# A change to a kernel

A Trainium2 kernel in Tile for eight cores. Each change is traced through the code before it is run; then its result is given, and at the end why.

## The inputs

From the reference program:

~~~python
kernel_name = 'mk_sandwich_d2_jaxref_r4_734202'
~~~

The reference program's inputs, by name, type and shape, before any split over the cores:

~~~text
L0_attn_x: bfloat16 [4, 1024, 256]
L0_attn_Wq: bfloat16 [256, 256]
L0_attn_Wk: bfloat16 [256, 256]
L0_attn_Wv: bfloat16 [256, 256]
L0_ffn_theta: bfloat16 [256, 256]
L0_ffn_phi: bfloat16 [256, 256]
L0_ffn_theta_noise: bfloat16 [256, 256]
L0_ffn_phi_noise: bfloat16 [256, 256]
L1_attn_w_qkv: bfloat16 [3, 16, 16, 256]
L1_attn_w_o: bfloat16 [256, 256]
L1_ffn_w1_w: bfloat16 [1024, 256]
L1_ffn_w1_s: bfloat16 [1024]
L1_ffn_w2_w: bfloat16 [1024, 256]
L1_ffn_w2_s: bfloat16 [1024]
L1_ffn_h1_w: bfloat16 [1024, 1024]
L1_ffn_h1_s: bfloat16 [1024]
L1_ffn_h2_w: bfloat16 [1024, 1024]
L1_ffn_h2_s: bfloat16 [1024]
L1_ffn_w3_w: bfloat16 [256, 1024]
L1_ffn_w3_s: bfloat16 [256]
~~~

## The kernel

This version passes the check below.

~~~python
import math
from contextlib import ExitStack
import ml_dtypes
import numpy as np
import concourse.bass as bass
import concourse.tile as tile
from concourse import mybir
BF = mybir.dt.bfloat16
F32 = mybir.dt.float32
ACT = mybir.ActivationFunctionType
ALU = mybir.AluOpType
AX = mybir.AxisListType
GROUPS = [list(range(8))]
LAG = 3
EPS = 1e-5
ALL8 = ("core_a", "core_b", "hbm")
def input_shard_spec():
    return {
        "L0_attn_x": (("core_a", "core_b"), None, None),
        "L1_ffn_w1_w": (ALL8, None),
        "L1_ffn_w2_w": (ALL8, None),
        "L1_ffn_h1_w": (ALL8, None),
        "L1_ffn_h2_w": (ALL8, None),
        "L1_ffn_w3_w": (None, ALL8),
        "L1_ffn_w1_s": (ALL8,),
        "L1_ffn_w2_s": (ALL8,),
        "L1_ffn_h1_s": (ALL8,),
        "L1_ffn_h2_s": (ALL8,),
    }
def const_table():
    t = np.zeros((2, 128, 192), np.float32)
    i = np.arange(128)
    q = np.arange(64)
    for j in range(2):
        ok = (i[None, :] <= i[:, None]) if j == 1 else (i[None, :] < i[:, None])
        t[j, :, 0:128] = np.where(ok, 0.0, -1e30)
        t[j, 0:64, 128:192] = q[:, None] <= q[None, :]
        t[j, 64:128, 128:192] = (q[:, None] <= q[None, :]) if j == 1 else (q[:, None] < q[None, :])
    return t.astype(ml_dtypes.bfloat16)
def static_table():
    t = np.zeros((128, 264), np.float32)
    i = np.arange(128)
    t[:, 0:128] = np.eye(128)
    t[:, 128:256] = np.where(i[None, :] <= i[:, None], 0.0, -1e30)
    t[:, 256:264] = i[:, None] // 16 == np.arange(8)[None, :]
    return t.astype(ml_dtypes.bfloat16)
def kernel(tc, ins, outs):
    nc = tc.nc
    out = outs[0]
    V, S, P, G, D = nc.vector, nc.scalar, nc.tensor, nc.gpsimd, nc.sync
    with (
        tc.sbuf_pool(name="cst", bufs=1) as cst,
        tc.sbuf_pool(name="wk", bufs=2) as wk,
        tc.psum_pool(name="ps", bufs=1) as ps,
    ):
        def psA(shape, dt=F32, name="pa"):
            return ps.tile(shape, dt, name=name, tag="pa", bufs=3)
        def psS(shape, dt=F32, name="pS"):
            return ps.tile(shape, dt, name=name, tag="pS", bufs=2)
        def copy(eng, out, in_):
            (eng.copy if eng is S else eng.tensor_copy)(out=out, in_=in_)
        jd = D.partition_id() % 2
        pid_v = V.partition_id()
        jv = pid_v % 2
        jp = P.partition_id() % 2
        jg = G.partition_id() % 2
        ctab = nc.inline_tensor(const_table(), name="ctab")
        stab = nc.inline_tensor(static_table(), name="stab")
        xb = cst.tile([128, 4, 2, 256], BF, name="xb", tag="g0")
        x_src = ins["L0_attn_x"][0].rearrange("(w p two) d -> p w two d", p=128, two=2)
        CS = cst.tile([128, 264], BF, name="CS")
        for w in range(2):
            D.dma_start(out=xb[:, 2 * w:2 * w + 2], in_=x_src[:, 2 * w:2 * w + 2])
            if w == 0:
                D.dma_start(out=CS[:], in_=stab[:])
        ang = [cst.tile([128, 2, 512], BF, name=f"ang{n}") for n in range(2)]
        D.dma_start(out=ang[1][:, 0], in_=ins["L0_ffn_phi"].rearrange("(b p) d -> p b d", p=128))
        D.dma_start(out=ang[1][:, 1], in_=ins["L0_ffn_phi_noise"].rearrange("(b p) d -> p b d", p=128))
        C = cst.tile([128, 192], BF, name="C")
        D.dma_start(out=C[:], in_=ctab[bass.ds(jd, 1)].rearrange("o p c -> (o p) c"))
        ident = CS[:, 0:128]
        mbias = [CS[:, 128:256], C[:, 0:128]]
        hmask = CS[:, 256:264]
        mask01 = C[:, 128:192]
        def load(nm, src, shape, eng, dt=BF):
            t = cst.tile(shape, dt, name=nm)
            eng.dma_start(out=t[:], in_=src)
            return t
        e0 = cst.tile([128, 4096], BF, name="e0", tag="hs1")
        e1 = cst.tile([128, 4096], BF, name="e1", tag="hs0")
        wqk_n = e1[:, 0:1024].rearrange("p (n b d) -> p n b d", n=2, b=2)
        S.dma_start(out=wqk_n[:, 0], in_=ins["L0_attn_Wq"].rearrange("(b p) d -> p b d", p=128))
        S.dma_start(out=wqk_n[:, 1], in_=ins["L0_attn_Wk"].rearrange("(b p) d -> p b d", p=128))
        S.dma_start(out=ang[0][:, 0], in_=ins["L0_ffn_theta"].rearrange("(b p) d -> p b d", p=128))
        S.dma_start(out=ang[0][:, 1], in_=ins["L0_ffn_theta_noise"].rearrange("(b p) d -> p b d", p=128))
        wv_n = load("wv_n", ins["L0_attn_Wv"].rearrange("(b p) d -> p b d", p=128), [128, 2, 256], S)
        wqkv_n = e1[:, 2048:3584].rearrange("p (b m) -> p b m", b=6)
        D.dma_start(out=wqkv_n, in_=ins["L1_attn_w_qkv"].rearrange("q h k m -> (q h k) m").rearrange("(b p) m -> p b m", p=128))
        wo_n = load("wo_n", ins["L1_attn_w_o"].rearrange("(b p) d -> p b d", p=128), [128, 2, 256], D)
        w12_n = cst.tile([128, 2, 256], BF, name="w12_n")
        D.dma_start(out=w12_n[:, 0], in_=ins["L1_ffn_w1_w"][:])
        D.dma_start(out=w12_n[:, 1], in_=ins["L1_ffn_w2_w"][:])
        h_n = cst.tile([128, 2, 1024], BF, name="h_n", tag="g1")
        D.dma_start(out=h_n[:, 0], in_=ins["L1_ffn_h1_w"][:])
        D.dma_start(out=h_n[:, 1], in_=ins["L1_ffn_h2_w"][:])
        sc_b = cst.tile([128, 6], BF, name="sc_b")
        D.dma_start(out=sc_b[:, 4:6], in_=ins["L1_ffn_w3_s"].rearrange("(b p) -> p b", p=128))
        w3_n = load("w3_n", ins["L1_ffn_w3_w"].rearrange("(b p) i -> p b i", p=128), [128, 2, 128], D)
        for n, k in enumerate(["w1_s", "w2_s", "h1_s", "h2_s"]):
            D.dma_start(out=sc_b[:, n:n + 1], in_=ins["L1_ffn_" + k].rearrange("(p b) -> p b", b=1))
        epsb = cst.tile([128, 1], F32, name="epsb")
        V.memset(epsb[:], EPS)
        floor = cst.tile([128, 1], F32, name="floor")
        V.memset(floor[:], 2.0 ** -60)
        csT = cst.tile([128, 2, 512], BF, name="csT")
        MAGIC = 12582912.0
        bia = cst.tile([128, 2], F32, name="bia")
        G.memset(bia[:, 0:1], 0.25)
        G.memset(bia[:, 1:2], MAGIC)
        S.preload_act_table_set("silu_and_others")
        def mean_var(src, mv):
            st = wk.tile([128, 6], F32, name="st", tag="st", bufs=8)
            V.bn_stats(out=st[:], in_=src)
            V.bn_aggr(out=mv, in_=st[:])
        def rstd_of(var, n, eps=True):
            r = wk.tile([128, n], F32, name="rstd", tag="rstd", bufs=8)
            S.activation(out=r[:], in_=var, func=ACT.Ln, bias=epsb[:] if eps else 0.0)
            S.activation(out=r[:], in_=r[:], func=ACT.Exp, scale=-0.5)
            return r
        def rstd_newton(var, n, eps=True, between=lambda n: None):
            v, y, t = (wk.tile([128, n], F32, name="nw" + c, tag="nw" + c, bufs=4) for c in "vyt")
            if eps:
                V.tensor_scalar(out=v[:], in0=var, scalar1=EPS, scalar2=None, op0=ALU.add)
                var = v[:]
            between(0)
            V.tensor_scalar(out=t[:].bitcast(mybir.dt.int32), in0=var.bitcast(mybir.dt.int32), scalar1=1, scalar2=None, op0=ALU.arith_shift_right)
            between(1)
            V.tensor_scalar(out=y[:].bitcast(mybir.dt.int32), in0=t[:].bitcast(mybir.dt.int32), scalar1=-1, scalar2=0x5F3759DF, op0=ALU.mult, op1=ALU.add)
            for i in range(2):
                between(2 + 3 * i)
                V.scalar_tensor_tensor(out=t[:], in0=y[:], scalar=-0.5, in1=y[:], op0=ALU.mult, op1=ALU.mult)
                between(3 + 3 * i)
                V.tensor_tensor(out=t[:], in0=t[:], in1=var, op=ALU.mult)
                between(4 + 3 * i)
                V.scalar_tensor_tensor(out=y[:], in0=t[:], scalar=1.5, in1=y[:], op0=ALU.add, op1=ALU.mult)
            return y
        def transpose_group(blocks, dst, eng):
            pt = psA([128, len(blocks), 128], BF, name="wtp")
            for i, b in enumerate(blocks):
                P.transpose(out=pt[:, i], in_=b, identity=ident)
            copy(eng, dst, pt[:])
        wqkT = e1[:, 1024:2048].rearrange("p (n b d) -> p n b d", n=2, b=2)
        A = cst.tile([128, 2, 256], BF, name="A")
        xn = e0[:, 0:2048].rearrange("p (w s d) -> p w s d", s=2, w=4)
        xnT = e0[:, 2048:4096].rearrange("p (k s q) -> p k s q", k=2, s=2)
        GT = cst.tile([128, 2, 512], BF, name="GT")
        xo = cst.tile([128, 4, 256], BF, name="xo")
        mv0 = [cst.tile([128, 4, 2], F32, name=f"mv0{h}") for h in range(2)]
        ta, tu = ([wk.tile([128, 512], F32, name=f"ang_{c}", tag="f2k", bufs=4) for _ in range(2)] for c in "au")
        def stat(hf, i):
            mean_var(xb[:, 2 * hf + i // 2, i % 2], mv0[hf][:, i])
        def norm(hf, r0):
            for i in range(4):
                V.tensor_scalar(out=xn[:, 2 * hf + i // 2, i % 2], in0=xb[:, 2 * hf + i // 2, i % 2],
                                scalar1=mv0[hf][:, i, 0:1], scalar2=r0[:, i:i + 1], op0=ALU.subtract, op1=ALU.mult)
        def xpose(hf):
            for s in range(2):
                transpose_group([xn[:, 2 * hf + w, s, 128 * k:128 * (k + 1)] for k in range(2) for w in range(2)],
                                xnT[:, :, s, 256 * hf:256 * hf + 256].rearrange("p k (w q) -> p k w q", w=2), S)
        def turns(n):
            S.activation(out=ta[n][:], in_=ta[n][:], func=ACT.Identity, scale=1.0 / (2 * math.pi), bias=bia[:, 0:1] if n == 0 else 0.0)
            S.activation(out=tu[n][:], in_=ta[n][:], func=ACT.Identity, bias=bia[:, 1:2])
        def gram(hf):
            for jb in range(2):
                pG = psA([128, 256], name="pG")
                for ib in range(2):
                    P.matmul(out=pG[:], lhsT=A[:, ib, 128 * jb:128 * (jb + 1)],
                             rhs=xnT[:, ib, bass.ds(jp, 1), 256 * hf:256 * (hf + 1)].rearrange("p o q -> p (o q)"), start=ib == 0, stop=ib == 1)
                copy(S if jb else V, GT[:, jb, 256 * hf:256 * (hf + 1)], pG[:])
        ET = mybir.EngineType
        with tc.manual_schedule(engines={ET.Activation, ET.Pool, ET.DVE, ET.PE}):
            for n in range(2):
                transpose_group([wqk_n[:, n, ib, 128 * db:128 * (db + 1)] for db in range(2) for ib in range(2)],
                                wqkT[:, n].rearrange("p a (b q) -> p (a b) q", b=2), S)
            for n in range(2):
                G.tensor_tensor(out=ta[n][:], in0=ang[n][:, 0], in1=ang[n][:, 1], op=ALU.add)
            G.tensor_copy(out=xo[:], in_=xb[:, :, bass.ds(jg, 1)].rearrange("p w o d -> p w (o d)"))
            for i in range(4):
                stat(0, i)
            r0 = rstd_newton(mv0[0][:, :, 1], 4, between=lambda n: stat(1, n // 2) if n % 2 == 0 and n < 8 else None)
            for ib in range(2):
                pA = psA([128, 256])
                for db in range(2):
                    P.matmul(out=pA[:], lhsT=wqkT[:, 0, db, 128 * ib:128 * (ib + 1)], rhs=wqkT[:, 1, db], start=db == 0, stop=db == 1)
                S.mul(out=A[:, ib], in_=pA[:], mul=1.0 / 16)
            turns(0)
            norm(0, r0)
            xpose(0)
            r1 = rstd_newton(mv0[1][:, :, 1], 4)
            norm(1, r1)
            turns(1)
            xpose(1)
            for n in range(2):
                V.scalar_tensor_tensor(out=ta[n][:], in0=tu[n][:], scalar=-MAGIC, in1=ta[n][:], op0=ALU.add, op1=ALU.subtract)
            S.activation(out=tu[0][:], in_=ta[0][:], func=ACT.Sin, scale=-6.283185)
            sin1 = S.activation(out=csT[:, :, 256:512], in_=ta[1][:].rearrange("p (b o) -> p b o", b=2), func=ACT.Sin, scale=-6.283185)
            G.tensor_scalar(out=csT[:, :, 0:256], in0=tu[0][:].rearrange("p (b o) -> p b o", b=2), scalar1=-1.0, scalar2=None, op0=ALU.add)
            S.preload_act_table_set("natural_log_exp_and_others")
            gram(0)
            gram(1)
            last_of = {e: [i for i in nc.cur_bb.bb.instructions if i.engine == e][-1] for e in (ET.Activation, ET.Pool, ET.DVE, ET.PE)}
        def centre(dst, src, eng, nm):
            for b in range(2):
                mv = cst.tile([128, 2], F32, name=f"cm_{nm}{b}")
                mean_var(src[b], mv[:])
                eng.tensor_scalar(out=dst[b], in0=src[b], scalar1=mv[:, 0:1], scalar2=None, op0=ALU.subtract)
        def post_ln(src, res, dst, var_extra=None, rstd=rstd_of, evac=False):
            mv = wk.tile([128, 2], F32, name="mv", tag="mv", bufs=8)
            mean_var(src, mv[:])
            if evac:
                e = wk.tile([128, 256], F32, name="evac", tag="z", bufs=3)
                S.copy(out=e[:], in_=src)
                src = e[:]
            if var_extra is not None:
                V.tensor_tensor(out=mv[:, 1:2], in0=mv[:, 1:2], in1=var_extra, op=ALU.add)
            r = rstd(mv[:, 1:2], 1, eps=var_extra is None)
            V.scalar_tensor_tensor(out=dst, in0=src, scalar=r[:], in1=res, op0=ALU.mult, op1=ALU.add)
        def pre_norm_T(x, dst, eng, rstd=rstd_of):
            mv = wk.tile([128, 2], F32, name="mvp", tag="mv", bufs=8)
            mean_var(x, mv[:])
            r = rstd(mv[:, 1:2], 1)
            xnb = wk.tile([128, 256], BF, name="xnb", tag="xnb", bufs=3)
            V.tensor_scalar(out=xnb[:], in0=x, scalar1=mv[:, 0:1], scalar2=r[:], op0=ALU.subtract, op1=ALU.mult)
            transpose_group([xnb[:, 128 * k:128 * (k + 1)] for k in range(2)], dst, eng)
        x2 = [cst.tile([128, 256], F32, name=f"x2_{t}") for t in range(4)]
        x2kv = [cst.tile([128, 2, 2, 2, 64], BF, name=f"x2kv{t}") for t in range(4)]
        xs = [cst.tile([128, 2, 128], BF, name=f"xs{t}") for t in range(4)]
        xall = [cst.tile([128, 8, 256], BF, name=f"xall{t}") for t in range(4)]
        def layer0(t):
            nk = 128 * (t + 1)
            sp = psS([128, 2, 512])
            for s in range(2):
                for k in range(2):
                    P.matmul(out=sp[:, s, 0:nk], lhsT=GT[:, k, 128 * t:128 * (t + 1)], rhs=xnT[:, k, s, 0:nk], start=k == 0, stop=k == 1)
                    if k == 0:
                        P.matmul(out=sp[:, s, nk - 128:nk], lhsT=ident, rhs=mbias[s], start=False, stop=False, skip_group_check=True)
            nm = wk.tile([128, 1], F32, name="nm", bufs=4)
            V.tensor_reduce(out=nm[:], in_=sp[:, :, 0:nk], axis=AX.XY, op=ALU.max, negate=True)
            yield
            pr = wk.tile([128, 2, 512], BF, name="pr")
            sm = wk.tile([128, 1], F32, name="sm", bufs=4)
            with tc.issue_after(sin1.ins):
                S.activation(out=pr[:, :, 0:nk], in_=sp[:, :, 0:nk], func=ACT.Exp, bias=nm[:], accum_out=sm[:])
            yield
            prT = wk.tile([128, 2, 4, 128], BF, name="prT")
            pt = psA([128, 2, 4, 128], BF, name="prt")
            for s in range(2):
                for w in range(t + 1):
                    P.transpose(out=pt[:, s, w], in_=pr[:, s, 128 * w:128 * (w + 1)], identity=ident)
            for s in range(2):
                copy(V if s else S, prT[:, s, 0:t + 1], pt[:, s, 0:t + 1])
            yield
            U = wk.tile([128, 2, 128], BF, name="U")
            pu = psA([128, 2, 128], name="pu")
            for db in range(2):
                for s in range(2):
                    for w in range(t + 1):
                        P.matmul(out=pu[:, db], lhsT=xn[:, w, s, 128 * db:128 * (db + 1)], rhs=prT[:, s, w],
                                 start=(s == 0 and w == 0), stop=(s == 1 and w == t))
            copy(S, U[:], pu[:])
            yield
            py = ps.tile([128, 256], F32, name="py", tag="pa", bufs=3)
            for db in range(2):
                P.matmul(out=py[:], lhsT=U[:, db], rhs=wv[:, db], start=db == 0, stop=db == 1)
            se = wk.tile([128, 1], F32, name="se", bufs=4)
            V.tensor_scalar(out=se[:], in0=sm[:], scalar1=sm[:], scalar2=EPS, op0=ALU.mult, op1=ALU.mult)
            x1 = wk.tile([128, 256], F32, name="x1", bufs=4)
            post_ln(py[:], xo[:, t], x1[:], var_extra=se[:], evac=True)
            yield
            x1T = wk.tile([128, 2, 128], BF, name="x1T", bufs=2)
            pre_norm_T(x1[:], x1T[:], S)
            yield
            pf = psS([128, 512], name="pf")
            for k in range(2):
                P.matmul(out=pf[:], lhsT=x1T[:, k], rhs=csT[:, k], start=k == 0, stop=k == 1)
            sq = wk.tile([128, 512], F32, name="sq", tag="f2k", bufs=4)
            S.activation(out=sq[:], in_=pf[:], func=ACT.Square)
            z = wk.tile([128, 256], F32, name="z", tag="z", bufs=3)
            G.tensor_tensor(out=z[:], in0=sq[:, 0:256], in1=sq[:, 256:512], op=ALU.add)
            S.activation(out=z[:], in_=z[:], func=ACT.Ln, bias=floor[:])
            S.activation(out=z[:], in_=z[:], func=ACT.Exp, scale=0.5)
            yield
            mv = wk.tile([128, 2], F32, name="mvz", tag="mv", bufs=8)
            mean_var(z[:], mv[:])
            r = rstd_of(mv[:, 1:2], 1)
            x2s = wk.tile([128, 256], F32, name="x2s", bufs=3)
            V.scalar_tensor_tensor(out=x2s[:], in0=z[:], scalar=r[:], in1=x1[:], op0=ALU.mult, op1=ALU.add)
            sh = wk.tile([128, 1], F32, name="sh", bufs=4)
            G.tensor_tensor(out=sh[:], in0=mv[:, 0:1], in1=r[:], op=ALU.mult)
            G.tensor_scalar(out=x2[t][:], in0=x2s[:], scalar1=sh[:], scalar2=None, op0=ALU.subtract)
            yield
            pre_norm_T(x2s[:], xs[t][:], S)
            with tc.collective(replica_groups=GROUPS, shared_outs=[xall[t][:]], sems=1, stream=f"xc{t}") as cc:
                inc = cc.remote_dma_broadcast_einops(
                    xall[t][:], xs[t][:].rearrange("p k q -> p (k q)"), remote_sem=cc.sems[0], repeat="R p f -> S p R f")
                cc.wait_inc(cc.sems[0], inc, acquire=[xall[t][:]])
            V.tensor_copy(out=x2kv[t][:, :, :, 0], in_=xs[t][:].rearrange("p k (b q) -> p k b q", b=2))
            yield
            V.tensor_copy(out=x2kv[t][:, :, :, 1],
                          in_=xall[t][:].rearrange("p (a j) f -> p a j f", j=2)[:, bass.ds(pid_v // 2, 1), bass.ds(1 - jv, 1)].rearrange("p a j (k b q) -> p (a j k) b q", k=2, b=2))
            yield
        wqkvT = cst.tile([128, 2, 768], BF, name="wqkvT")
        woT = cst.tile([128, 2, 256], BF, name="woT")
        wo_c = cst.tile([128, 2, 256], BF, name="wo_c")
        send = cst.tile([128, 22, 128], BF, name="send")
        wall = cst.tile([128, 8, 22, 128], BF, name="wall")
        w3_s = cst.tile([128, 2, 128], BF, name="w3_s")
        w3_c = cst.tile([128, 2, 128], BF, name="w3_c")
        def wtp(blocks, dst, eng):
            pt = ps.tile([128, len(blocks), 128], BF, name="wtp2", tag="acc", bufs=1)
            for i, b in enumerate(blocks):
                P.transpose(out=pt[:, i], in_=b, identity=ident)
            copy(eng, dst, pt[:])
        scf = cst.tile([128, 6], F32, name="scf")
        def weights():
            V.tensor_copy(out=scf[:], in_=sc_b[:])
            V.tensor_scalar(out=w12_n[:, 0], in0=w12_n[:, 0], scalar1=scf[:, 0:1], scalar2=None, op0=ALU.mult)
            V.tensor_scalar(out=w12_n[:, 1], in0=w12_n[:, 1], scalar1=scf[:, 1:2], scalar2=0.5, op0=ALU.mult, op1=ALU.mult)
            for n in range(2):
                V.tensor_scalar(out=h_n[:, n], in0=h_n[:, n], scalar1=scf[:, 2 + n:3 + n], scalar2=None, op0=ALU.mult)
            for k in range(2):
                wtp([wqkv_n[:, b, 128 * k:128 * (k + 1)] for b in range(6)], wqkvT[:, k].rearrange("p (b q) -> p b q", b=6), S if k else V)
                yield
            wtp([wo_n[:, b, 128 * k:128 * (k + 1)] for k in range(2) for b in range(2)],
                wo_c[:].rearrange("p k (b q) -> p (k b) q", b=2), S)
            centre([woT[:, b] for b in range(2)], [wo_c[:, b] for b in range(2)], G, "wo")
            yield
            wtp([w12_n[:, n, 128 * k:128 * (k + 1)] for n in range(2) for k in range(2)], send[:, 0:4], V)
            yield
            for n in range(2):
                wtp([h_n[:, n, 128 * k:128 * (k + 1)] for k in range(8)], send[:, 4 + 8 * n:12 + 8 * n], V if n else S)
                yield
            for b in range(2):
                S.activation(out=w3_s[:, b], in_=w3_n[:, b], func=ACT.Copy, scale=scf[:, 4 + b:5 + b])
            wtp([w3_s[:, b] for b in range(2)], w3_c[:], S)
            mv3 = cst.tile([128, 2], F32, name="mv3")
            mean_var(w3_c[:].rearrange("p b q -> p (b q)"), mv3[:])
            G.tensor_scalar(out=send[:, 20:22], in0=w3_c[:], scalar1=mv3[:, 0:1], scalar2=None, op0=ALU.subtract)
            yield
        late = tc.issue_after(last_of[ET.Pool])
        late.__enter__()
        hm = cst.tile([128, 8, 128], BF, name="hm")
        G.tensor_copy(out=hm[:], in_=hmask.unsqueeze(2).to_broadcast([128, 8, 128]))
        peh = [cst.tile([128, 8, 128], BF, name=f"peh{n}") for n in range(2)]
        for n in range(2):
            G.memset(peh[n][:], 0.0)
        kT = [cst.tile([128, 2, 2, 128], BF, name=f"kT{t}") for t in range(4)]
        va = [cst.tile([128, 2, 16, 17], BF, name=f"va{t}") for t in range(4)]
        for t in range(4):
            G.memset(va[t][:], 1.0)
        late.__exit__(None, None, None)
        x3 = [cst.tile([128, 256], F32, name=f"x3_{t}") for t in range(4)]
        x3T = [cst.tile([128, 2, 256], BF, name=f"x3T{t}") for t in range(2)]
        qms = {}
        last_exp = [None]
        def qkv_q(t):
            pq = psA([128, 2, 128], name="pq")
            for T in range(2):
                for k in range(2):
                    P.matmul(out=pq[:, T], lhsT=wqkvT[:, k, 128 * T:128 * (T + 1)], rhs=xs[t][:, k], start=k == 0, stop=k == 1)
            qs = wk.tile([128, 2, 128], BF, name="qs")
            V.tensor_scalar(out=qs[:], in0=pq[:], scalar1=0.25, scalar2=None, op0=ALU.mult)
            qms[t] = qm = wk.tile([128, 2, 8, 128], BF, name="qm")
            for T in range(2):
                (V if t < 2 else G).tensor_tensor(out=qm[:, T], in0=hm[:], in1=qs[:, T].unsqueeze(1).to_broadcast([128, 8, 128]), op=ALU.mult)
        def qkv_kv(t):
            e = S if t < 2 else V
            pk = psA([128, 2, 256], name="pk")
            for T in range(2):
                for k in range(2):
                    P.matmul(out=pk[:, T], lhsT=wqkvT[:, k, 256 + 128 * T:256 + 128 * (T + 1)],
                             rhs=x2kv[t][:, k].rearrange("p b s q -> p (b s q)"), start=k == 0, stop=k == 1)
            copy(e, kT[t][:].rearrange("p T b q -> p T (b q)"), pk[:])
            pv = psA([128, 2, 256], name="pv")
            for b in range(2):
                for k in range(2):
                    P.matmul(out=pv[:, b], lhsT=x2kv[t][:, k, b].rearrange("p s q -> p (s q)"), rhs=wqkvT[:, k, 512:768], start=k == 0, stop=k == 1)
            copy(e, va[t][:, :, :, 0:16], pv[:].rearrange("p b (h c) -> p b h c", c=16))
        def attend(t, acc, hooks):
            qm = qms[t]
            units = [(kb, T) for kb in range(2 * t + 2) for T in range(2)]
            pend = []
            def scores(kb, T):
                half = kb == 2 * t + 1
                q0 = 64 if half else 0
                sp = psS([128, 8, 128], name="sp")
                for g in range(2):
                    P.matmul(out=sp[:, 4 * g:4 * g + 4, q0:128], lhsT=kT[kb // 2][:, T, kb % 2],
                             rhs=qm[:, T, 4 * g:4 * g + 4, q0:128], start=True, stop=True)
                pe = peh[T] if half else wk.tile([128, 8, 128], BF, name="pe", bufs=4)
                last_exp[0] = S.activation(out=pe[:, :, q0:128], in_=sp[:, :, q0:128], func=ACT.Exp)
                if kb >= 2 * t:
                    V.tensor_tensor(out=pe[:, :, q0:q0 + 64], in0=pe[:, :, q0:q0 + 64],
                                    in1=mask01.unsqueeze(1).to_broadcast([128, 8, 64]), op=ALU.mult)
                return pe
            def values(kb, T, pe):
                for h in range(8):
                    P.matmul(out=acc[:, 8 * T + h], lhsT=pe[:, h], rhs=va[kb // 2][:, kb % 2, 8 * T + h],
                             start=kb == 0 and T == 0 and h == 0, stop=kb == 2 * t + 1, skip_group_check=True)
            for n, (kb, T) in enumerate(units):
                pend.append((kb, T, scores(kb, T)))
                if len(pend) > 1:
                    values(*pend.pop(0))
                if n in hooks:
                    hooks[n]()
                yield
            values(*pend.pop(0))
        def finish_a(t, acc):
            rc = wk.tile([128, 16], F32, name="rc")
            V.reciprocal(out=rc[:], in_=acc[:, :, 16])
            at = wk.tile([128, 16, 16], BF, name="at")
            V.tensor_tensor(out=at[:], in0=acc[:, :, 0:16], in1=rc[:].unsqueeze(2).to_broadcast([128, 16, 16]), op=ALU.mult)
            return at[:].rearrange("p h c -> p (h c)")
        def finish_b(t, atf, rstd=rstd_of):
            aT = wk.tile([128, 2, 128], BF, name="aT")
            transpose_group([atf[:, 128 * k:128 * (k + 1)] for k in range(2)], aT[:], V)
            po = psA([128, 256], name="po")
            for k in range(2):
                P.matmul(out=po[:], lhsT=aT[:, k], rhs=woT[:, k], start=k == 0, stop=k == 1)
            post_ln(po[:], x2[t][:], x3[t][:], rstd=rstd)
        def finish_c(t, rstd=rstd_of):
            pre_norm_T(x3[t][:], x3T[t // 2][:, :, 128 * (t % 2):128 * (t % 2) + 128], V, rstd=rstd)
        hs = [cst.tile([128, 8, 512], BF, name=f"h{n}", tag=f"hs{n % 2}") for n in range(1, 3)]
        hs.insert(0, None)
        def gate(rs, t0, t1, busy=False):
            n, m = 128 * (t1 - t0), len(rs)
            c0, q0 = 128 * t0, 128 * (t0 % 2)
            if busy:
                pp = [psA([128, m, n], name=f"p{i}") for i in (1, 2)]
            else:
                p12 = psS([128, 2, 512], name="p12")
                pp = [p12[:, i, 0:m * n].rearrange("p (m n) -> p m n", m=m) for i in range(2)]
            for i in range(2):
                for j, r in enumerate(rs):
                    for k in range(2):
                        P.matmul(out=pp[i][:, j], lhsT=wall[:, r, 2 * i + k], rhs=x3T[t0 // 2][:, k, q0:q0 + n], start=k == 0, stop=k == 1)
            a = wk.tile([128, m, n], F32, name="th", tag="f2k", bufs=4)
            S.activation(out=a[:], in_=pp[0][:], func=ACT.Tanh, scale=0.5)
            V.scalar_tensor_tensor(out=a[:], in0=a[:], scalar=1.0, in1=pp[0][:], op0=ALU.add, op1=ALU.mult)
            V.tensor_tensor(out=hs[0][:, rs[0]:rs[0] + m, c0:c0 + n], in0=pp[1][:], in1=a[:], op=ALU.mult)
        def hidden(n, rs, t0, t1):
            w, m = 128 * (t1 - t0), len(rs)
            c0 = 128 * t0
            ph = psS([128, m, w], name="ph")
            for j, r in enumerate(rs):
                for k in range(8):
                    P.matmul(out=ph[:, j], lhsT=wall[:, r, 4 + 8 * n + k], rhs=hs[n][:, k, c0:c0 + w], start=k == 0, stop=k == 7)
            return S.activation(out=hs[n + 1][:, rs[0]:rs[0] + m, c0:c0 + w], in_=ph[:], func=ACT.Gelu)
        def groups(n):
            return [list(range(i, i + n)) for i in range(0, 8, n)]
        N = rstd_newton
        tail = []
        def attn_main():
            qkv_q(0)
            qkv_q(1)
            qkv_kv(0)
            qkv_kv(1)
            yield
            prev = None
            for t in range(4):
                acc = ps.tile([128, 16, 17], F32, name="acc", tag="acc", bufs=1)
                hooks = {}
                if t == 1:
                    hooks[4] = lambda: (qkv_q(2), qkv_kv(2))
                if t == 2:
                    hooks[1] = lambda: (qkv_q(3), qkv_kv(3))
                if t:
                    b = 1 if t == 3 else 3
                    hooks[b] = lambda t=t, a=prev: finish_b(t - 1, a, rstd=N)
                    hooks[b + 2] = lambda t=t: finish_c(t - 1, rstd=N)
                if t == 3:
                    hs[0] = cst.tile([128, 8, 512], BF, name="h0", tag="hs0")
                    for i, rs in enumerate(groups(2)):
                        hooks[6 + 2 * i] = lambda rs=rs: gate(rs, 0, 2, busy=True)
                yield from attend(t, acc, hooks)
                prev = finish_a(t, acc)
            tail.append(prev)
        with ExitStack() as st:
            for i in last_of.values():
                st.enter_context(tc.issue_after(i))
            wv = cst.tile([128, 2, 256], BF, name="wv")
            centre([wv[:, b] for b in range(2)], [wv_n[:, b] for b in range(2)], G, "wv")
            wgen, agen = weights(), attn_main()
            first, second = [[layer0(t) for t in p] for p in ((0, 1), (2, 3))]
            n = 0
            while first or second:
                for g in first + (second if n >= LAG else []):
                    if next(g, g) is g:
                        (first if g in first else second).remove(g)
                n += 1
                if n <= 2 or n > 7:
                    next(wgen, None)
                if not first:
                    for _ in range(4):
                        next(agen)
            for _ in wgen:
                pass
        last_send = [i for i in nc.cur_bb.bb.instructions if 'RemoteDMA' in type(i).__name__ and i.engine == ET.Pool][-1]
        with tc.issue_after(last_send), tc.collective(replica_groups=GROUPS, shared_outs=[wall[:]], sems=1, stream="wc") as cc:
            inc = cc.remote_dma_broadcast_einops(
                wall[:].rearrange("p r b q -> p r (b q)"), send[:].rearrange("p b q -> p (b q)"), remote_sem=cc.sems[0], repeat="R p f -> S p R f")
            cc.wait_inc(cc.sems[0], inc, acquire=[wall[:]])
        for _ in agen:
            pass
        with tc.issue_after(last_exp[0].ins):
            S.preload_act_table_set("gelu_and_others")
        for i, rs in enumerate(groups(4)):
            gate(rs, 2, 3)
            if i == 0:
                finish_b(3, tail[0], rstd=N)
                finish_c(3, rstd=N)
        for rs in groups(2):
            hidden(0, rs, 0, 2)
        for rs in groups(4):
            gate(rs, 3, 4)
        for rs in groups(2):
            hidden(0, rs, 2, 4)
        gat = [cst.tile([128, 8, 256], BF, name=f"gat{t}", tag=f"g{t}") for t in range(4)]
        def last(t, rstd):
            pf = ps.tile([128, 256], F32, name="pf3", tag="acc", bufs=1)
            for k in range(8):
                P.matmul(out=pf[:], lhsT=hs[2][:, k, 128 * t:128 * (t + 1)], rhs=wall[:, k, 20:22].rearrange("p b q -> p (b q)"), start=k == 0, stop=k == 7)
            o = wk.tile([128, 256], BF, name="o", bufs=4)
            post_ln(pf[:], x3[t][:], o[:], rstd=rstd)
            with tc.collective(replica_groups=GROUPS, shared_outs=[gat[t][:]], sems=1, stream=f"gc{t}") as cc:
                inc = cc.remote_dma_broadcast_einops(gat[t][:], o[:], remote_sem=cc.sems[0], repeat="R p f -> S p R f")
                cc.wait_inc(cc.sems[0], inc, acquire=[gat[t][:]])
            dst = out.rearrange("b (w p two) d -> w p b two d", p=128, two=2)[t]
            (D if t % 2 == 0 else S).dma_start(out=dst, in_=gat[t][:].rearrange("p (b two) d -> p b two d", two=2))
        todo = []
        for t0, t1 in ((0, 2), (2, 3), (3, 4)):
            for i, rs in enumerate(groups(2 // (t1 - t0) * 2 if t1 - t0 == 1 else 2)):
                g = hidden(1, rs, t0, t1)
                if i == 0:
                    for t in todo:
                        last(t, rstd_newton)
            todo = range(t0, t1)
        with tc.issue_after(g.ins):
            S.preload_act_table_set("natural_log_exp_and_others")
        last(3, rstd_of)
~~~

## The check

Each version is built for the chip and then run in the instruction-level simulator with its race detector on. The run must end, and the outputs must be finite and agree with the reference within bounds. A version can fail by a data race, a semaphore race, a deadlock, NaN or inf, wrong values, a read of memory that it has not written, or a refusal by the build. The simulator fills memory that was never written with NaN and refuses most reads of bytes that still belong to an earlier tile. Tile gives a tile its slot at its first write; tiles of one tag take their slots in the order in which the code first writes them, while other ready work may be reordered; a deadlock over slots is found when the kernel is built.

## Change 1, to the kernel above

~~~diff
--- before.py
+++ after.py
@@ -178,6 +178,7 @@
                              rhs=xnT[:, ib, bass.ds(jp, 1), 256 * hf:256 * (hf + 1)].rearrange("p o q -> p (o q)"), start=ib == 0, stop=ib == 1)
                 copy(S if jb else V, GT[:, jb, 256 * hf:256 * (hf + 1)], pG[:])
         ET = mybir.EngineType
+        dummy = cst.tile([128, 2], F32, name="dummy")
         with tc.manual_schedule(engines={ET.Activation, ET.Pool, ET.DVE, ET.PE}):
             for n in range(2):
                 transpose_group([wqk_n[:, n, ib, 128 * db:128 * (db + 1)] for db in range(2) for ib in range(2)],
@@ -185,6 +186,7 @@
             for n in range(2):
                 G.tensor_tensor(out=ta[n][:], in0=ang[n][:, 0], in1=ang[n][:, 1], op=ALU.add)
             G.tensor_copy(out=xo[:], in_=xb[:, :, bass.ds(jg, 1)].rearrange("p w o d -> p w (o d)"))
+            V.memset(dummy[:, bass.ds(jv, 1)], 0.0)
             for i in range(4):
                 stat(0, i)
             r0 = rstd_newton(mv0[0][:, :, 1], 4, between=lambda n: stat(1, n // 2) if n % 2 == 0 and n < 8 else None)
@@ -488,6 +490,7 @@
         with ExitStack() as st:
             for i in last_of.values():
                 st.enter_context(tc.issue_after(i))
+            st.enter_context(tc.manual_schedule(engines={ET.DVE}))
             wv = cst.tile([128, 2, 256], BF, name="wv")
             centre([wv[:, b] for b in range(2)], [wv_n[:, b] for b in range(2)], G, "wv")
             wgen, agen = weights(), attn_main()
~~~

### Trace

1. The diff, hunk by hunk.
 - Hunk 1 allocates `dummy`, [128, 2] F32, pool `cst`, own tag, 8 bytes per partition.
 - Hunk 2 adds `V.memset(dummy[:, bass.ds(jv, 1)], 0.0)` inside the first manual block, between the G copy into `xo` and the `stat(0, i)` loop.
 - Hunk 3 enters `tc.manual_schedule(engines={ET.DVE})` on the `ExitStack`, so it covers `centre(wv)`, the whole `while first or second` loop and `for _ in wgen`. It touches no shape, but fixes the DVE order there to code order. PE, Activation and Pool stay free.

2. Does the memset hold? `jv = pid_v % 2` is 0 or 1 and is held on V, the engine that issues the memset. Column 0 or 1 of 2 is inside the tile, fp32 at a 4-byte offset is aligned, and SBUF is legal for VectorE. Nothing reads `dummy`, so the unwritten column is never met. Its DVE neighbours (`epsb`/`floor` memsets or `bn_stats`) share no bytes with it. Harmless.

3. Hunk 3: can DVE code order block on a slot? A fixed order is dangerous where a DVE instruction waits for a slot whose release is a later DVE instruction. The candidate is tag `acc`, `bufs=1`, with two users inside the block: `wtp` (`name="wtp2", tag="acc", bufs=1`) and `attn_main` (`acc = ps.tile([128, 16, 17], ..., tag="acc", bufs=1)`). Which comes first in code needs the loop run by hand.

4. `layer0` yields ten times: after `nm`, `sm`, `prT`, `U`, `x1`, `x1T`, `z`, `x2`, and the two `x2kv` copies. Its eleventh `next` ends it. Trip 1 (n=0) advances `first` once; trip 11 removes both of its generators, and `not first` holds from there. `second` starts at n=3, trip 4, and ends in trip 14.

5. `weights` yields seven times: wqkv k=0, wqkv k=1, wo, w12, h1, h2, w3. `n <= 2 or n > 7`, tested after `n += 1`, advances it on trips 1, 2, 8, 9, 10, 11, 12. So the h2 block runs in trip 11 and the w3 block in trip 12, each ahead of that trip's `next(agen)` calls.

6. `agen` gets four calls per trip from trip 11. Call 1: the qkv work for t=0 and 1. Call 2: t=0, unit 0, scores only, since `len(pend) > 1` is false. Call 3: unit 1, then `values(0, 0, pe)`, whose matmul first writes acc(0). Call 4: unit 2 and `values(0, 1, pe)`. Trip 11 ends with acc(0) written and still open: four units exist for t=0 (kb 0..1, T 0..1). In trip 12, call 5 does unit 3, and call 6 does the last `values` and `finish_a(0, acc)`.

7. Between them, at the start of trip 12's generator work, the w3 block runs `wtp([w3_s[:, b] for b in range(2)], w3_c[:], S)`. Its `wtp2` tile is first written after acc(0) in code, so it takes the single `acc` slot only after acc(0) is released. That release needs every reader of acc(0): `V.reciprocal(out=rc[:], in_=acc[:, :, 16])` and the `V.tensor_tensor` into `at`.

8. What does DVE do in between? The w3 block goes on to `mean_var(w3_c[...], mv3[:])`, a `V.bn_stats` on `w3_c`. `w3_c` is written by the S copy out of `wtp2`. In DVE code order this `bn_stats` stands ahead of the `reciprocal` of call 6. The chain is: reciprocal behind bn_stats, bn_stats on the S copy, the copy on the transposes, the transposes on the slot, and the slot on the reciprocal. That is a cycle.

9. Could another line break it? PE being free does not help, because tiles of one tag are first written in code order, so `wtp2` cannot go ahead of acc(0). Before the change the scheduler could put the reciprocal ahead of `bn_stats`; the new context removes exactly that. The Trainium skill's PSUM page says only TensorE, VectorE and ScalarE reach PSUM, and both readers of acc(0) are written on V, so no other engine performs them.

10. Earlier `wtp` calls, with V copies on trips 1, 9 and 11, precede acc(0) in code and close without a cycle.

11. Weighing: the memset is clean. The DVE order closes a slot cycle on acc(0) and the w3 transpose, whatever the timing of the other engines. A slot deadlock is found when the kernel is built, ahead of any run. The forecast is a deadlock.

Verdict before the run: it deadlocks (chance of passing: 4 in 100).

### Result

The version deadlocked.

~~~text
concourse.bass_interp.DeadlockException: Deadlock detected!
Tile wtp2_927 (needed by I-928, InstMatmult from kernel.py::324) is waiting for a slot of tag 'acc' of pool 'ps' (bufs=1); all of that tag's slots are held by acc_853.
Tile pe_1036 (needed by I-1037, InstActivation from kernel.py::403) is waiting for a slot of tag 'pe' (without tag= or offset=, a tile's tag is its name) of pool 'wk' (bufs=4); all of that tag's slots are held by pe_965, pe_970, pe_983, pe_998.
Tile sp_1105 (needed by I-1106, InstMatmult from kernel.py::400) is waiting for a slot of tag 'pS' of pool 'ps' (bufs=2); all of that tag's slots are held by sp_1033, sp_1069.
If the tiles on a line above must be live at the same time, raise bufs= for their tag or give some of them another tag.
Core 0, ins I-929, InstMatmult from kernel.py::324 deadlocked waiting for instruction I-928, InstMatmult from kernel.py::324 to start in instruction I-929
Core 0, ins I-930, InstTensorCopy from kernel.py::61 deadlocked waiting for instruction I-929, InstMatmult from kernel.py::324 to complete in instruction I-930
Core 0, ins I-930, InstTensorCopy from kernel.py::61 deadlocked waiting for instruction I-928, InstMatmult from kernel.py::324 to complete in instruction I-930
Core 0, ins I-933, InstBNStats from kernel.py::123 deadlocked waiting for instruction I-930, InstTensorCopy from kernel.py::61 to complete in instruction I-933
Core 0, ins I-934, InstBNStatsAggregate from kernel.py::124 deadlocked waiting for instruction I-933, InstBNStats from kernel.py::123 to complete in instruction I-934
Core 0, ins I-935, InstTensorScalarPtr from kernel.py::350 deadlocked waiting for instruction I-930, InstTensorCopy from kernel.py::61 to complete in instruction I-935
Core 0, ins I-935, InstTensorScalarPtr from kernel.py::350 deadlocked waiting for instruction I-934, InstBNStatsAggregate from kernel.py::124 to complete in instruction I-935
[cut]
~~~

## Trying a fix

Steps 7 and 8 found it: `wtp2_927` is the w3 tile behind `acc_853`, and `I-933` the `bn_stats` ahead of the reciprocal. The w3 block must precede call 3 of `agen`; starting the second run of `wgen` at trip 7 puts it in trip 11, before every call.

~~~diff
--- before.py
+++ after.py
@@ -502,5 +502,5 @@
                         (first if g in first else second).remove(g)
                 n += 1
-                if n <= 2 or n > 7:
+                if n <= 2 or n > 6:
                     next(wgen, None)
                 if not first:
~~~

The seven weight blocks now run on trips 1, 2, 7, 8, 9, 10, 11, so no `wtp2` tile is written while an attention accumulator is open. Counted in code order, live tiles stay within two for `pS`, three for `z` and four for `pe`; the `pe` and `pS` waits followed from the blocked `acc`. Inputs and arithmetic are unchanged. The remaining risk is an unseen wait in the fixed DVE order, and it weighs little. Chance of passing: 90 in 100.

The patched version passed the check.

The run confirms that the cycle goes once the w3 block precedes the first write of the attention accumulator; the patched version was not run on a chip. The patch cures the fault for the check and keeps DVE pinned. The "must" of the try was too strict: by the code, the w3 block could also stand between calls 6 and 7 of `agen`, after `finish_a(0, acc)` and before the next accumulator is first written; that place was not run. Five weight blocks move one trip earlier in code. A second `acc` slot was no alternative: three `pa` banks, four `pS` banks and one `acc` bank fill all eight of PSUM.

## Why change 1 failed

The deciding rule, from the check's text, is that tiles of one tag are first written in code order. The `wtp2` tile of the w3 block could therefore not overtake the open attention accumulator in the single `acc` slot. In the kernel before the change DVE was free, so the reciprocal in `finish_a` could go ahead of the `bn_stats` on `w3_c`.

On a chip. The build stops while the instructions are being ordered, so no program exists and nothing reaches a chip.

The trace in hindsight. The forecast was right. Step 8 decided it, on the trip count of steps 4 to 7. The meaning given to `manual_schedule(engines={ET.DVE})`, DVE held to code order, rests on its name, since its definition is not printed; the printed part of the chain holds only slot and data waits and the order of the two transposes, but the deadlock under it, and the pass of the patched version with the w3 block moved and DVE still pinned, support it. The result also bears out step 9: freedom of PE did not break the cycle. Step 7 is loose in one place: the w3 block is not at the start of trip 12's generator work, since the two generators of `second` advance before it; the cycle does not depend on that.

To carry over. When an engine is pinned to code order, list the tiles of each tag whose slots can all be taken in order of first write, and check that no instruction of that engine which needs a later tile, directly or through other instructions, stands ahead of an instruction of that engine on which the release of its slot depends.
